# A change to a kernel

A Trainium2 kernel in raw Bass. Each change is traced through the code before it is run; then its result is given, and at the end why.

## The inputs

From the reference program:

~~~python
kernel_name = 'mk_xattn_ffn_d1_seqx_r4_6466b8'
~~~

The reference program's inputs, by name, type and shape:

~~~text
x: float32 [16, 128, 512]
ctx_2048: float32 [16, 128, 512]
L0_xattn_Wq: float32 [512, 512]
L0_xattn_Wk: float32 [128, 512]
L0_xattn_Wv: float32 [128, 512]
L0_xattn_Wfc: float32 [512, 512]
L0_xattn_bfc: float32 [512]
L0_ffn_w_gating: float32 [2, 512, 2048]
L0_ffn_w_linear: float32 [2048, 512]
~~~

## The kernel

This version passes the check below. Parts that the changes do not touch are left out, as marked.

~~~python
from contextlib import ExitStack
import concourse.bass as bass
from concourse import mybir
F32 = mybir.dt.float32
F32R = mybir.dt.float32r
F16 = mybir.dt.float16
BF16 = mybir.dt.bfloat16
FP8 = mybir.dt.float8e4
ALU = mybir.AluOpType
ACT = mybir.ActivationFunctionType
AX_X = mybir.AxisListType.X
P = 128
D = 512
KT = D // P
BATCHES = 16
SEQ = 128
NB = 4
TOK = NB * SEQ
BLOCKS = BATCHES // NB
HEADS, GROUPS, HD = 32, 8, 16
HPG = HEADS // GROUPS
PAIRS = GROUPS // 2
HIDDEN = 2048
HT = HIDDEN // P
# ... lines 25 to 27 left out
TILES = NB * GROUPS
LAG = 3
PBUF = LAG + 1
VPARTS = 3
VW = VPARTS * HD + 1
UHEADS = 2 * HPG
USES = HEADS // UHEADS
CHUNK = 1024
MAX_ROWS = 4
SROWS = 96
W_KV, W_Q, W_FC, W_GATE, W_LIN = 0, 1, 3, 5, 5 + HT
CHUNKS = W_LIN + HT // 2
W_EARLY = 8
# ... lines 41 to 49 stand in the diff
        def sb(name, shape, dt):
            return ctx.enter_context(nc.sbuf_tensor(name, shape, dt))
        def shared(first, second):
            with ExitStack() as inner:
                a = [inner.enter_context(nc.sbuf_tensor(*s)) for s in first]
            b = [ctx.enter_context(nc.sbuf_tensor(*s)) for s in second]
            return a + b
        def sem(name):
            return ctx.enter_context(nc.semaphore(name))
        wk = sb("wk", [P, 2, KT, P], F32R)
        wv = sb("wv", [P, KT, 2, P], F32R)
        wq = sb("wq", [P, 2, KT, D], F32R)
        wfc = sb("wfc", [P, 2, KT, D], F32R)
        wgate8 = sb("wgate8", [P, HT, KT, 2, P], FP8)
# ... lines 64 to 66 left out
        max_sel = sb("max_sel", [P, 2, P], F32)
        half_neg = sb("half_neg", [P, NB], F32)
        stage, act8 = shared([("stage", [P, 2, CHUNK], F32)], [("act8", [P, HT, TOK], FP8)])
        xin = sb("xin", [P, NB, D], F32)
        x1 = sb("x1", [P, NB, D], F32)
        xn2 = sb("xn2", [P, D], F32)
        cin = sb("cin", [P, KT, TOK], F32)
        cq = sb("cq", [P, 2, KT, TOK], F32R)
# ... lines 75 to 77 left out
        khl = sb("khl", [P, 2, TOK], F32R)
        xn, qs = shared([("xn", [P, 2, D], F32)], [("qs", [P, PAIRS, HPG, TOK], F32R)])
        ks = sb("ks", [P, PAIRS, 2, TOK], F32R)
        vt = sb("vt", [P, NB, GROUPS, VW], BF16)
        vhalf, vsum, vrest, gate, ff, prod = shared(
            [("vhalf", [P, NB, P], F32), ("vsum", [P, NB, P], F32), ("vrest", [P, NB, P], F32)],
# ... lines 84 to 90 stand in the diff
        aoT = sb("aoT", [P, 2, KT, P], F32R)
        x2T = sb("x2T", [P, KT, TOK], FP8)
        y = sb("y", [P, D], BF16)
        bn1 = sb("bn1", [P, NB, 6], F32)
        mv1 = sb("mv1", [P, NB, 2], F32)
        var1 = sb("var1", [P, NB], F32)
        rstd1 = sb("rstd1", [P, NB], F32)
        bn2 = sb("bn2", [P, 6], F32)
        mv2 = sb("mv2", [P, 2], F32)
        var2 = sb("var2", [P, 1], F32)
        rstd2 = sb("rstd2", [P, 1], F32)
        bank = [ctx.enter_context(nc.psum_tensor(f"bank{i}", [P, D], F32)) for i in range(8)]
        A, T, O, G = bank[0:2], bank[2:4], bank[4:6], bank[6:8]
        x_in = [sem(f"x_in{b}") for b in range(NB)]
        c_in = sem("c_in")
        w_in = [sem(f"w_in{i}") for i in range(2)]
# ... lines 107 to 113 stand in the diff
        consts = sem("consts")
        w_hi = sem("w_hi")
        w_used = sem("w_used")
        sel_in = sem("sel_in")
        c_hi, c_lo = sem("c_hi"), sem("c_lo")
        stat1, mv1_ok, var1_ok, rstd1_ok, xn_ok = (
            sem("stat1"), sem("mv1_ok"), sem("var1_ok"), sem("rstd1_ok"), sem("xn_ok"))
        xT_done, xT_hi, xT_lo = sem("xT_done"), sem("xT_hi"), sem("xT_lo")
        k_done, k_hi, k_lo = sem("k_done"), sem("k_hi"), sem("k_lo")
        v_done, v_half, v_sum, v_hi, v_rest, v_mid, v_ok = (
            sem("v_done"), sem("v_half"), sem("v_sum"), sem("v_hi"), sem("v_rest"), sem("v_mid"), sem("v_ok"))
        q_done, q_hi, q_lo = sem("q_done"), sem("q_hi"), sem("q_lo")
        xb_ok = sem("xb_ok")
        s_done, max_ok, mhi_ok, mneg_ok, mT_done, mrow_ok = (
            sem("s_done"), sem("max_ok"), sem("mhi_ok"), sem("mneg_ok"), sem("mT_done"), sem("mrow_ok"))
        st_done, p32_ok, phi_ok, plo_ok = sem("st_done"), sem("p32_ok"), sem("phi_ok"), sem("plo_ok")
        pv_done, osum_ok, orec_ok, ao_ok = sem("pv_done"), sem("osum_ok"), sem("orec_ok"), sem("ao_ok")
        aoT_done, aoT_hi, aoT_lo, fc_done = sem("aoT_done"), sem("aoT_hi"), sem("aoT_lo"), sem("fc_done")
        x1_ok, stat2, mv2_ok, var2_ok, rstd2_ok, xn2_ok, x2T_done, x2T_ok = (
            sem("x1_ok"), sem("stat2"), sem("mv2_ok"), sem("var2_ok"), sem("rstd2_ok"), sem("xn2_ok"),
            sem("x2T_done"), sem("x2T_ok"))
        gate_done, ff_done, gate_ok, ff_ok, gelu_ok, prod_ok, act_ok = (
            sem("gate_done"), sem("ff_done"), sem("gate_ok"), sem("ff_ok"), sem("gelu_ok"), sem("prod_ok"),
            sem("act_ok"))
        lin_done, y_ok, out_ok = sem("lin_done"), sem("y_ok"), sem("out_ok")
        def tok(b):
            return slice(b * SEQ, (b + 1) * SEQ)
        def is_first(t):
            return isinstance(t, int) and t == 0
        block = ctx.enter_context(nc.Block())
        @block.sync
        def _(sp):
            def load_chunk(c):
                if c >= 2:
                    sp.wait_ge(w_used, c - 1)
                sp.dma_start(stage[:, c % 2, :], w_d[c]).then_inc(w_in[c % 2], 16)
            def stack_k(t):
                sp.wait_ge(k_lo, t + 1)
                if is_first(t):
                    sp.wait_ge(zeroed, 1)
                for pair in range(PAIRS):
                    for par in range(2):
                        for slot, part in enumerate((0, 0, 1)):
# ... lines 157 to 165 stand in the diff
                                     cq[32 * pair:32 * pair + 32, part, js, :].bitcast(F32)).then_inc(q_stacked, 16)
            def stack_max(t, i):
                sp.wait_ge(mrow_ok, NB * t + i + 1)
# ... lines 169 to 175 stand in the diff
            def next_input(t, i):
                sp.wait_ge(xb_ok, NB * t + i + 1)
# ... lines 178 to 207 stand in the diff
            for c in (W_Q + 1, W_FC, W_FC + 1):
                load_chunk(c)
            moves(0, False)
            with sp.Fori(1, BLOCKS - 1) as t:
                moves(t, False)
            moves(BLOCKS - 1, True)
            for i in range(NB):
                store(BLOCKS - 1, i)
            for i in range(NB):
                sp.wait_ge(stored[i], 16 * BLOCKS)
        @block.tensor
        def _(pe):
            def three(out, a, b, first, last):
                pe.matmul(out, a[1], b[0], start=first, stop=False)
                pe.matmul(out, a[0], b[1], start=False, stop=False)
                return pe.matmul(out, a[0], b[0], start=False, stop=last)
            def project_k(t):
                if is_first(t):
                    pe.wait_ge(w_used, W_KV + 1)
                else:
                    pe.wait_ge(phi_ok, TILES * t)
                for k in range(KT):
                    pe.wait_ge(c_lo, KT * t + k + 1)
                    mm = three(T[0][:, :], [wk[:, p, k, :] for p in range(2)], [cq[:, p, k, :] for p in range(2)],
                               k == 0, k == KT - 1)
                mm.then_inc(k_done, 1)
            def project_v(t):
                if not is_first(t):
                    pe.wait_ge(orec_ok, NB * USES * t)
                for b in range(NB):
                    out = O[b // 2][:, 2 * P * (b % 2):2 * P * (b % 2) + 2 * P]
                    for k in range(KT):
                        for part in (1, 0):
                            mm = pe.matmul(out, cq[:, part, k, tok(b)], wv[:, k, :, :].rearrange("p a n -> p (a n)"),
# ... lines 242 to 244 left out
            def turn_x(t, b):
                pe.wait_ge(xn_ok, NB * t + b + 1)
                if b == 0 and not is_first(t):
                    pe.wait_ge(mrow_ok, NB * t)
                if b >= 2:
                    pe.wait_ge(xT_lo, NB * t + b - 1)
                if is_first(t) and b == 0:
                    pe.wait_ge(consts, 1)
                for k in range(KT):
                    mm = pe.transpose(A[b % 2][:, k * P:(k + 1) * P], xn[:, b % 2, k * P:(k + 1) * P], ident[:, :])
                mm.then_inc(xT_done, 1)
            def project_q(t, j):
                if j == 0:
                    pe.wait_ge(xT_lo, NB * t + NB)
                    if is_first(t):
                        pe.wait_ge(w_used, W_Q + 2)
                if j >= 2:
                    pe.wait_ge(q_lo, HPG * t + j - 1)
                for k in range(KT):
                    mm = three(A[j % 2][:, :], [wq[:, p, k, j * P:(j + 1) * P] for p in range(2)],
                               [xT[:, p, k, :] for p in range(2)], k == 0, k == KT - 1)
                mm.then_inc(q_done, 1)
            def scores(t, i, s):
                pair, j0 = s // 2, 2 * (s % 2)
# ... lines 269 to 281 stand in the diff
                pe.wait_ge(mneg_ok, NB * t + i + 1)
                pe.transpose(A[0][:, 0:P], mneg[:, :].bitcast(F32), ident[:, :]).then_inc(mT_done, 1)
# ... lines 284 to 290 stand in the diff
                    pe.wait_ge(phi_ok, TILES * t + n - 1)
                pe.matmul(T[n % 2][:, :], ks[0:SROWS + MAX_ROWS, g // 2, g % 2, tok(i)],
                          qs[0:SROWS + MAX_ROWS, g // 2, :, tok(i)], start=True, stop=True).then_inc(st_done, 1)
            def weigh_values(t, n):
                i, g = divmod(n, GROUPS)
                m = n // 2
                pe.wait_ge(plo_ok, TILES * t + n + 1)
                if n == 0:
                    pe.wait_ge(v_ok, t + 1)
                if n % 2 == 0 and m >= 2:
                    pe.wait_ge(orec_ok, NB * USES * t + m - 1)
                for j in range(HPG):
                    c = (HPG * (n % 2) + j) * VW
                    out = O[m % 2][:, c:c + VW]
                    pe.matmul(out, plo[:, n % PBUF, tok(j)], vt[:, i, g, :], start=True, stop=False)
                    mm = pe.matmul(out, phi[:, n % PBUF, tok(j)], vt[:, i, g, :], start=False, stop=True)
                mm.then_inc(pv_done, 1)
            def turn_out(t, i):
                pe.wait_ge(ao_ok, USES * (NB * t + i + 1))
# ... lines 310 to 313 left out
                for k in range(KT):
                    mm = pe.transpose(G[1][:, k * P:(k + 1) * P], ao[:, k * P:(k + 1) * P], ident[:, :])
                mm.then_inc(aoT_done, 1)
            def project_out(t, i):
# ... lines 318 to 320 left out
                for k in range(KT):
                    mm = three(G[1][:, :], [aoT[:, p, k, :] for p in range(2)], [wfc[:, p, k, :] for p in range(2)],
                               k == 0, k == KT - 1)
                mm.then_inc(fc_done, 1)
            def turn_x2(t, i):
                pe.wait_ge(xn2_ok, NB * t + i + 1)
                for k in range(KT):
                    mm = pe.transpose(G[1][:, k * P:(k + 1) * P], xn2[:, k * P:(k + 1) * P], ident[:, :])
                mm.then_inc(x2T_done, 1)
            turn = pe.alloc_register("turn")
# ... lines 331 to 335 left out
            def up(f, u):
                count = in_register(HT * f + u if u else NB * (f + 1))
                pe.wait_ge(w_used, W_LIN)
                pe.wait_ge(gate_ok if u else x2T_ok, count)
                for k in range(KT):
                    mm = pe.matmul(G[0][:, :], wgate8[:, u, k, 0, :], x2T[:, k, :], start=k == 0, stop=k == KT - 1)
                mm.then_inc(gate_done, 1)
                if u:
                    pe.wait_ge(w_used, W_LIN)
                    pe.wait_ge(ff_ok, count)
                for k in range(KT):
                    mm = pe.matmul(G[1][:, :], wgate8[:, u, k, 1, :], x2T[:, k, :], start=k == 0, stop=k == KT - 1)
                mm.then_inc(ff_done, 1)
            def down(f, i, lo, hi):
                if lo == hi:
                    return
                if lo == 0:
                    count = in_register(NB * f + i if i else HT * (f + 1))
                    pe.wait_ge(w_used, CHUNKS)
                    pe.wait_ge(y_ok if i else act_ok, count)
                for h in range(lo, hi):
# ... lines 357 to 372 stand in the diff
                for j in range(1, HPG):
                    project_q(t, j)
# ... lines 375 to 408 stand in the diff
            turn_x2(f, NB - 1)
            for u in range(HT):
                up(f, u)
# ... lines 412 to 414 left out
        def _(act):
            def weight_hi(c, pairs):
                act.wait_ge(w_in[c % 2], 16 * (c // 2 + 1))
# ... lines 418 to 429 stand in the diff
                    act.copy(vhalf[:, 2 * h:2 * h + 2, :],
                             O[h][:, :].rearrange("p (b a n) -> p b a n", b=2, a=2)[:, :, 1, :]).then_inc(v_half, 1)
            def values_hi(t):
                act.wait_ge(v_sum, 2 * t + 2)
                act.copy(vt[:, :, :, 0:HD], vsum[:, :, :].rearrange("p b (g d) -> p b g d", g=GROUPS)).then_inc(v_hi, 1)
            def values_mid(t):
                act.wait_ge(v_rest, t + 1)
                act.copy(vt[:, :, :, HD:2 * HD],
# ... lines 438 to 443 stand in the diff
                if not is_first(t):
                    act.wait_ge(k_stacked, 16 * K_MOVES * t)
                act.copy(khl[:, 0, :], T[0][:, :]).then_inc(k_hi, 1)
            def queries_hi(t, j):
                act.wait_ge(q_done, HPG * t + j + 1)
# ... lines 449 to 455 stand in the diff
                    act.wait_ge(plo_ok, TILES * t + n - PBUF + 1)
                act.activation(p32[:, n % PBUF, :], T[n % 2][:, :], ACT.Exp, scale=QUARTER).then_inc(p32_ok, 1)
                if n >= PBUF:
                    act.wait_ge(pv_done, TILES * t + n - PBUF + 1)
                act.activation(phi[:, n % PBUF, :], T[n % 2][:, :], ACT.Exp, scale=QUARTER).then_inc(phi_ok, 1)
            def out_hi(t, i):
                act.wait_ge(aoT_done, NB * t + i + 1)
                act.copy(aoT[:, 0, :, :], G[1][:, :].rearrange("p (k n) -> p k n", k=KT)).then_inc(aoT_hi, 1)
            def x2_out(t, i):
                act.wait_ge(consts, 1)
                act.wait_ge(x2T_done, NB * t + i + 1)
                act.activation(x2T[:, :, tok(i)], G[1][:, :].rearrange("p (k n) -> p k n", k=KT), ACT.Copy,
                               saturate=False).then_inc(x2T_ok, 1)
            def up_out(f, u):
# ... lines 470 to 472 left out
                if u == 0:
                    act.wait_ge(v_ok, f + 2 if not (isinstance(f, int) and f == BLOCKS - 1) else BLOCKS)
                act.copy(gate[:, u % 2, :], G[0][:, :]).then_inc(gate_ok, 1)
                act.wait_ge(ff_done, HT * f + u + 1)
                act.copy(ff[:, u % 2, :], G[1][:, :]).then_inc(ff_ok, 1)
                act.wait_ge(gate_ok, HT * f + u + 1)
                act.activation(gate[:, u % 2, :], gate[:, u % 2, :], ACT.Gelu_apprx_tanh).then_inc(gelu_ok, 1)
            def down_out(f, i):
                act.wait_ge(lin_done, NB * f + i + 1)
# ... lines 482 to 540 stand in the diff
            for u in range(HT):
                up_out(f, u)
            for i in range(NB):
                down_out(f, i)
        @block.vector
        def _(dve):
            def low(dst, src, high):
                return dve.tensor_tensor(dst, src, high.bitcast(F32), ALU.subtract)
            def weight_lo(c, triples):
                dve.wait_ge(w_hi, c + 1)
                for dst, src, high in triples:
                    ins = low(dst, src, high)
                ins.then_inc(w_used, 1)
            def square_lo(c, w, h):
                rows = slice(2 * h, 2 * h + 2)
                weight_lo(c, [(w[:, 1, rows, :], stage[:, c % 2, :].rearrange("p (k n) -> p k n", k=2), w[:, 0, rows, :])])
            def weight_fp8(c):
# ... lines 558 to 563 left out
                dve.tensor_scalar(dst, stage[:, c % 2, :], FP8_MAX, -FP8_MAX, ALU.min, ALU.max,
                                  saturate=False).then_inc(w_used, 1)
            def chunk(c):
                if c < W_GATE:
# ... lines 568 to 590 stand in the diff
                dve.wait_ge(k_hi, t + 1)
                low(khl[:, 1, :], T[0][:, :], khl[:, 0, :]).then_inc(k_lo, 1)
            def values_sum(t):
                for h in range(2):
                    dve.wait_ge(v_half, 2 * t + h + 1)
                    dve.tensor_tensor(vsum[:, 2 * h:2 * h + 2, :],
                                      O[h][:, :].rearrange("p (b a n) -> p b a n", b=2, a=2)[:, :, 0, :],
                                      vhalf[:, 2 * h:2 * h + 2, :], ALU.add).then_inc(v_sum, 1)
            def xT_low(t, b):
                dve.wait_ge(xT_hi, NB * t + b + 1)
                low(xT[:, 1, :, tok(b)], A[b % 2][:, :].rearrange("p (k n) -> p k n", k=KT),
                    xT[:, 0, :, tok(b)]).then_inc(xT_lo, 1)
            def queries_lo(t, j):
                dve.wait_ge(q_hi, HPG * t + j + 1)
                low(cq[:, 1, j, :], A[j % 2][:, :], cq[:, 0, j, :]).then_inc(q_lo, 1)
            def maxima(t, i, s):
# ... lines 607 to 613 stand in the diff
                dve.wait_ge(max_ok, TILES * t + GROUPS * (i + 1))
                dve.tensor_scalar(mneg[:, 0:HEADS], flat, NEG, None, ALU.mult).then_inc(mhi_ok, 1)
# ... lines 616 to 630 stand in the diff
                dve.tensor_tensor(ao[:, u * P:(u + 1) * P].rearrange("p (h d) -> p h d", h=UHEADS),
                                  osum[:, b, :].rearrange("p (h d) -> p h d", h=UHEADS),
                                  orec[:, b, :].rearrange("p (h o) -> p h o", o=1).broadcast_to([P, UHEADS, HD]),
                                  ALU.mult).then_inc(ao_ok, 1)
            def out_lo(t, i):
                dve.wait_ge(aoT_hi, NB * t + i + 1)
                low(aoT[:, 1, :, :], G[1][:, :].rearrange("p (k n) -> p k n", k=KT), aoT[:, 0, :, :]).then_inc(aoT_lo, 1)
            def residual(t, i):
# ... lines 639 to 643 left out
                dve.wait_ge(consts, 1)
# ... lines 645 to 659 left out
                dve.wait_ge(prod_ok, HT * f + u + 1)
                dve.tensor_scalar(act8[:, u, :], prod[:, u % 2, :], FP8_MAX, -FP8_MAX, ALU.min, ALU.max,
                                  saturate=False).then_inc(act_ok, 1)
# ... lines 663 to 696 stand in the diff
                    for c in range(W_FC, W_EARLY):
                        chunk(c)
                for u in range(HT):
                    if not first:
# ... lines 701 to 724 stand in the diff
                        finish(t - 1, i - 1)
                    if g == 5 and 1 <= i < NB:
                        out_lo(t, i - 1)
                    if g == 7 and 1 <= i < NB:
# ... lines 729 to 740 stand in the diff
            norm2_apply(f, NB - 1)
            for u in range(HT):
# ... lines 743 to 749 left out
        def _(pool):
            def rstd(dst, var, n):
                return pool.tensor_tensor(dst, var, half_neg[:, 0:n], ALU.pow)
            def norm_rstd(t, b):
                pool.wait_ge(var1_ok, NB * t + b + 1)
                rstd(rstd1[:, b:b + 1], var1[:, b:b + 1], 1).then_inc(rstd1_ok, 1)
# ... lines 756 to 758 left out
            def values_parts(t):
                def part(n):
                    return vt[:, :, :, n * HD:(n + 1) * HD]
                rest = vrest[:, :, :].rearrange("p b (g d) -> p b g d", g=GROUPS)
                pool.wait_ge(v_hi, t + 1)
                pool.tensor_tensor(rest, vsum[:, :, :].rearrange("p b (g d) -> p b g d", g=GROUPS), part(0),
# ... lines 765 to 767 left out
            def weights_lo(t, n):
                pool.wait_ge(phi_ok, TILES * t + n + 1)
                pool.tensor_tensor(plo[:, n % PBUF, :], p32[:, n % PBUF, :], phi[:, n % PBUF, :],
                                   ALU.subtract).then_inc(plo_ok, 1)
            def add_bias(t, i):
                if is_first(t):
                    pool.wait_ge(x_in[i], 16)
# ... lines 775 to 787 stand in the diff
                    if n < TILES:
                        weights_lo(t, n)
                    if g == 5 and 1 <= i < NB:
# ... lines 791 to 796 stand in the diff
            pool.memset(mneg[:, :].bitcast(F32), 0.0)
            pool.memset(vt[:, :, :, VW - 1:VW], 1.0)
# ... lines 799 to 803 left out
            rows = max_sel[SROWS:P, :, :]
# ... lines 805 to 807 left out
            pool.affine_select(out=rows, in_=rows, compare_op=ALU.not_equal, fill=1.0, base=-2,
                               pattern=[[-1, 2], [0, P]], channel_multiplier=1).then_inc(consts, 1)
# ... lines 810 to 818 stand in the diff
    import concourse.bacc as bacc
    from concourse.bass_utils import run_bass_kernel_spmd
    def host(name):
        return np.asarray(inputs[name])
    x = host("x").reshape(BLOCKS, NB, SEQ, D)
    ctx = host("ctx_2048").reshape(BLOCKS, TOK, KT, P).transpose(0, 3, 2, 1)
    wk = host("L0_xattn_Wk").T.reshape(KT, P, P).transpose(1, 0, 2)
    wv = host("L0_xattn_Wv").T.reshape(KT, P, P).transpose(1, 0, 2)
    wq = host("L0_xattn_Wq").reshape(GROUPS, HPG, HD, KT, P).transpose(4, 3, 1, 0, 2)
    wfc = host("L0_xattn_Wfc").T.reshape(KT, P, D).transpose(1, 0, 2)
# ... lines 829 to 845 left out
~~~

## The check

Each version is built for the chip and then run in the instruction-level simulator with its race detector on. The run must end, and the outputs must be finite and agree with the reference within bounds. A version can fail by a data race, a semaphore race, a deadlock, NaN or inf, wrong values, a read of memory that it has not written, or a refusal by the build. The simulator fills memory that was never written with NaN and refuses most reads of bytes that still belong to an earlier tile. The race detector takes semaphore waits and drains, with what follows from them, as order. Queue order serves between TensorE's matmuls and transposes, except in the row-tile case below; on another engine it does not order a compute instruction's write after an earlier compute instruction's read, whatever the distance. It also counts as data races, when nothing orders them, two engines on one PSUM bank and 32-partition quadrant, reads included; two matmuls from different row tiles of one tiling mode into one bank and quadrant; and two Pool instructions in which different Q7 cores both read or both write the same 16 partitions, the cores being counted from each operand's start partition. A wait on an engine's compute instruction covers its earlier compute instructions. Most reads of SBUF or PSUM bytes last written under another tensor's name are refused, padding included.

## Change 1, to the kernel above

~~~diff
--- before.py
+++ after.py
@@ -41,9 +41,11 @@
 LIN_PIECES = [(0, 0), (0, 2), (2, 4), (4, 6), (6, 8), (8, 11), (11, 14), (14, 16)]
 SLOTS = TILES + LAG + 1
 K_MOVES = PAIRS * 2 * 3
-Q_MOVES = 2 * PAIRS * 3
-SCORES_AFTER = [5, 6, 7, 8]
-MAX_AFTER = 11
+Q_MOVES = PAIRS * 3
+SCORES_BESIDE = {3: [(0, 0), (0, 1)], 4: [(0, 2), (0, 3)], 5: [(0, 4), (0, 5)], 6: [(0, 6), (0, 7)],
+                 8: [(1, 0)], 9: [(1, 1)], 10: [(1, 2)], 11: [(1, 3)], 12: [(1, 4)], 13: [(1, 5)],
+                 14: [(1, 6)], 15: [(1, 7)]}
+MAX_BESIDE = 8
 def xattn_ffn_kernel(nc, x_d, ctx_d, w_d, bfc_d, out_d):
     ctx = ExitStack()
     with ctx:
@@ -84,7 +86,7 @@
             [("gate", [P, 2, TOK], BF16), ("ff", [P, 2, TOK], BF16), ("prod", [P, 2, TOK], BF16)])
         mx = sb("mx", [P, 2, PAIRS, HPG], F32)
         mneg = sb("mneg", [P, P], F32R)
-        mrow = sb("mrow", [64, P], F32R)
+        mrow = sb("mrow", [64, 2, P], F32R)
         osum = sb("osum", [P, 2, P], F32)
         orec = sb("orec", [P, 2, UHEADS], F32)
         ao = sb("ao", [P, D], F32)
@@ -107,7 +109,7 @@
         b_in = sem("b_in")
         k_stacked = sem("k_stacked")
         q_stacked = sem("q_stacked")
-        m_stacked = sem("m_stacked")
+        m_stacked = [sem(f"m_stacked{i}") for i in range(2)]
         stored = [sem(f"stored{b}") for b in range(NB)]
         zeroed = sem("zeroed")
         filled = sem("filled")
@@ -157,9 +159,8 @@
                             src, dst = 32 * pair + HD * par, 32 * slot + HD * par
                             sp.dma_start(ks[dst:dst + HD, pair, par, :].bitcast(F32),
                                          khl[src:src + HD, part, :].bitcast(F32)).then_inc(k_stacked, 16)
-            def stack_q(t, half):
-                js = slice(2 * half, 2 * half + 2)
-                sp.wait_ge(q_lo, HPG * t + 2 * half + 2)
+            def stack_q(t, js):
+                sp.wait_ge(q_lo, HPG * t + js.stop)
                 for pair in range(PAIRS):
                     for slot, part in enumerate((0, 1, 0)):
                         sp.dma_start(qs[32 * slot:32 * slot + 32, pair, js, :].bitcast(F32),
@@ -169,7 +170,7 @@
                 n = PAIRS * HPG
                 for r in range(MAX_ROWS):
                     sp.dma_start(qs[SROWS + r:SROWS + r + 1, :, :, tok(i)].rearrange("o a j k -> o (a j) k").bitcast(F32),
-                                 mrow[r * n:(r + 1) * n, :].bitcast(F32)).then_inc(m_stacked, 16)
+                                 mrow[r * n:(r + 1) * n, i % 2, :].bitcast(F32)).then_inc(m_stacked[i % 2], 16)
             def store(f, i):
                 sp.wait_ge(out_ok, NB * f + i + 1)
                 sp.dma_start(out_d[f, i], x1[:, i, :]).then_inc(stored[i], 16)
@@ -178,30 +179,39 @@
                 sp.dma_start(xin[:, i, :], x_d[t + 1, i]).then_inc(x_in[i], 16)
             def moves(t, last):
                 first = is_first(t)
+                if not last:
+                    sp.wait_ge(c_lo, KT * (t + 1))
+                    sp.dma_start(cin[:, :, :], ctx_d[t + 1]).then_inc(c_in, 16)
                 stack_k(t)
-                if not last:
-                    sp.dma_start(cin[:, :, :], ctx_d[t + 1]).then_inc(c_in, 16)
-                stack_q(t, 0)
-                stack_q(t, 1)
-                if first:
+                if first:
+                    stack_q(t, slice(0, HPG // 2))
+                    stack_q(t, slice(HPG // 2, HPG))
                     for c in range(W_FC + 2, W_EARLY):
                         load_chunk(c)
+                else:
+                    stack_q(t, slice(0, HPG))
                 stack_max(t, 0)
+                if not first:
+                    stack_max(t, 1)
                 for n in range(SLOTS):
                     i, g = divmod(n, GROUPS)
                     if first and W_EARLY + n < CHUNKS:
                         load_chunk(W_EARLY + n)
+                    if first and n == 2:
+                        stack_max(t, 1)
+                    if g == 2 and 1 <= i < NB - 1:
+                        stack_max(t, i + 1)
                     if g == 2 and i and not first:
                         store(t - 1, i - 1)
-                    if g == 6 and i + 1 < NB:
-                        stack_max(t, i + 1)
                     if g == 6 and i and not last:
                         next_input(t, i - 1)
                 if not last:
                     next_input(t, NB - 1)
+            for b in range(2):
+                sp.dma_start(xin[:, b, :], x_d[0, b]).then_inc(x_in[b], 16)
             load_chunk(W_KV)
             sp.dma_start(cin[:, :, :], ctx_d[0]).then_inc(c_in, 16)
-            for b in range(NB):
+            for b in range(2, NB):
                 sp.dma_start(xin[:, b, :], x_d[0, b]).then_inc(x_in[b], 16)
             load_chunk(W_Q)
             sp.dma_start(bias[:, :], bfc_d.partition_broadcast(P)).then_inc(b_in, 16)
@@ -269,13 +279,13 @@
                 n = GROUPS * i + s
                 if n == 0:
                     pe.wait_ge(k_stacked, 16 * K_MOVES * (t + 1))
-                    pe.wait_ge(q_stacked, 16 * Q_MOVES * (t + 1))
+                    pe.wait_ge(q_stacked, 16 * Q_MOVES * (t + 2))
                 if n >= 2:
                     pe.wait_ge(max_ok, TILES * t + n - 1)
-                if i and s == 0:
+                if i and s == 1:
                     pe.wait_ge(mrow_ok, NB * t + i)
                 for j in range(2):
-                    mm = pe.matmul(A[s % 2][:, 2 * SEQ * j:2 * SEQ * (j + 1)], qs[0:SROWS, pair, j0 + j, tok(i)],
+                    mm = pe.matmul(A[(s + 1) % 2][:, 2 * SEQ * j:2 * SEQ * (j + 1)], qs[0:SROWS, pair, j0 + j, tok(i)],
                                    ks[0:SROWS, pair, :, tok(i)], start=True, stop=True)
                 mm.then_inc(s_done, 1)
             def turn_max(t, i):
@@ -284,7 +294,7 @@
             def scores_t(t, n):
                 i, g = divmod(n, GROUPS)
                 if g == 0:
-                    pe.wait_ge(m_stacked, 16 * MAX_ROWS * (NB * t + i + 1))
+                    pe.wait_ge(m_stacked[i % 2], 16 * MAX_ROWS * (NB // 2 * t + i // 2 + 1))
                     if is_first(t) and i == 0:
                         pe.wait_ge(sel_in, 1)
                 if n >= 2:
@@ -357,16 +367,19 @@
                     mm = pe.matmul(G[0][:, :], act8[:, h, tok(i)], wlin8[:, h, :], start=h == 0, stop=h == HT - 1)
                 if hi == HT:
                     mm.then_inc(lin_done, 1)
-            def step(t):
+            def step(t, last):
                 first = is_first(t)
+                if first:
+                    turn_x(t, 0)
+                    turn_x(t, 1)
                 project_k(t)
                 if not first:
                     turn_out(t - 1, NB - 1)
                 project_v(t)
+                turn_x(t, 2)
                 if not first:
                     project_out(t - 1, NB - 1)
-                for b in range(NB):
-                    turn_x(t, b)
+                turn_x(t, 3)
                 project_q(t, 0)
                 if not first:
                     turn_x2(t - 1, NB - 1)
@@ -375,34 +388,36 @@
                 for u in range(HT):
                     if not first:
                         up(t - 1, u)
-                    if u in SCORES_AFTER:
-                        s = 2 * SCORES_AFTER.index(u)
-                        scores(t, 0, s)
-                        scores(t, 0, s + 1)
-                    if u == MAX_AFTER:
+                    if u == MAX_BESIDE:
                         turn_max(t, 0)
+                    for i, s in SCORES_BESIDE.get(u, []):
+                        scores(t, i, s)
                 for n in range(SLOTS):
                     i, g = divmod(n, GROUPS)
-                    if g < 4 and i + 1 < NB:
-                        scores(t, i + 1, 2 * g)
-                        scores(t, i + 1, 2 * g + 1)
+                    if g == 0 and i + 1 < NB:
+                        turn_max(t, i + 1)
+                    if i + 2 < NB:
+                        scores(t, i + 2, g)
                     if n < TILES:
                         scores_t(t, n)
                     if not first and n < TILES:
                         down(t - 1, i, *LIN_PIECES[g])
                     if 0 <= n - LAG < TILES:
                         weigh_values(t, n - LAG)
-                    if g == 5 and i + 1 < NB:
-                        turn_max(t, i + 1)
                     if g == 4 and 1 <= i < NB:
                         turn_out(t, i - 1)
                     if g == 6 and 1 <= i < NB:
                         project_out(t, i - 1)
                     if g == 1 and i >= 2:
                         turn_x2(t, i - 2)
-            step(0)
-            with pe.Fori(1, BLOCKS) as t:
-                step(t)
+                    if n == TILES + 2 and not last:
+                        turn_x(t + 1, 0)
+                if not last:
+                    turn_x(t + 1, 1)
+            step(0, False)
+            with pe.Fori(1, BLOCKS - 1) as t:
+                step(t, False)
+            step(BLOCKS - 1, True)
             f = BLOCKS - 1
             turn_out(f, NB - 1)
             project_out(f, NB - 1)
@@ -418,12 +433,12 @@
                 for dst, src in pairs:
                     ins = act.copy(dst, src)
                 ins.then_inc(w_hi, 1)
-            def context_hi(t):
-                act.wait_ge(c_in, 16 * (t + 1))
-                if not is_first(t):
-                    act.wait_ge(q_stacked, 16 * Q_MOVES * t)
-                for k in range(KT):
-                    act.copy(cq[:, 0, k, :], cin[:, k, :]).then_inc(c_hi, 1)
+            def context_hi(t, k):
+                if k == 0:
+                    act.wait_ge(c_in, 16 * (t + 1))
+                    if not is_first(t):
+                        act.wait_ge(q_stacked, 16 * Q_MOVES * (t + 1))
+                act.copy(cq[:, 0, k, :], cin[:, k, :]).then_inc(c_hi, 1)
             def values_half(t):
                 for h in range(2):
                     act.wait_ge(v_done, 2 * t + h + 1)
@@ -438,6 +453,8 @@
                          vrest[:, :, :].rearrange("p b (g d) -> p b g d", g=GROUPS)).then_inc(v_mid, 1)
             def xT_high(t, b):
                 act.wait_ge(xT_done, NB * t + b + 1)
+                if b == 0 and not is_first(t):
+                    act.wait_ge(pv_done, TILES * t)
                 act.copy(xT[:, 0, :, tok(b)], A[b % 2][:, :].rearrange("p (k n) -> p k n", k=KT)).then_inc(xT_hi, 1)
             def keys_hi(t):
                 act.wait_ge(k_done, t + 1)
@@ -449,7 +466,7 @@
                 act.copy(cq[:, 0, j, :], A[j % 2][:, :]).then_inc(q_hi, 1)
             def max_rows(t, i):
                 act.wait_ge(mT_done, NB * t + i + 1)
-                act.copy(mrow[:, :], A[0][0:64, 0:P]).then_inc(mrow_ok, 1)
+                act.copy(mrow[:, i % 2, :], A[0][0:64, 0:P]).then_inc(mrow_ok, 1)
             def weights(t, n):
                 act.wait_ge(st_done, TILES * t + n + 1)
                 if n >= PBUF:
@@ -482,59 +499,69 @@
                 if i:
                     act.wait_ge(out_ok, NB * f + i)
                 act.copy(y[:, :], G[0][:, :]).then_inc(y_ok, 1)
-            def step(t):
+            def select_rows():
+                act.wait_ge(consts, 1)
+                act.wait_ge(zeroed, 1)
+                for pair in range(PAIRS):
+                    for b in range(NB):
+                        ins = act.copy(ks[SROWS:P, pair, :, tok(b)], max_sel[SROWS:P, :, :])
+                ins.then_inc(sel_in, 1)
+            def square_hi(c, w, h):
+                weight_hi(c, [(w[:, 0, 2 * h:2 * h + 2, :], stage[:, c % 2, :].rearrange("p (k n) -> p k n", k=2))])
+            def step(t, last):
                 first = is_first(t)
-                context_hi(t)
+                if first:
+                    for k in range(KT):
+                        context_hi(t, k)
+                xT_high(t, 0)
+                xT_high(t, 1)
+                if first:
+                    square_hi(W_Q, wq, 0)
+                    square_hi(W_Q + 1, wq, 1)
+                keys_hi(t)
                 if not first:
                     out_hi(t - 1, NB - 1)
-                if first:
-                    for c in range(2):
-                        ks_ = slice(2 * c, 2 * c + 2)
-                        weight_hi(W_Q + c, [(wq[:, 0, ks_, :], stage[:, (W_Q + c) % 2, :].rearrange("p (k n) -> p k n", k=2))])
-                keys_hi(t)
                 values_half(t)
-                for b in range(NB):
-                    xT_high(t, b)
+                xT_high(t, 2)
+                xT_high(t, 3)
                 values_hi(t)
                 values_mid(t)
+                if first:
+                    select_rows()
                 queries_hi(t, 0)
                 if not first:
                     x2_out(t - 1, NB - 1)
                 for j in range(1, HPG):
                     queries_hi(t, j)
                 if first:
-                    for c in range(2):
-                        ks_ = slice(2 * c, 2 * c + 2)
-                        weight_hi(W_FC + c, [(wfc[:, 0, ks_, :], stage[:, (W_FC + c) % 2, :].rearrange("p (k n) -> p k n", k=2))])
+                    square_hi(W_FC, wfc, 0)
+                    square_hi(W_FC + 1, wfc, 1)
                 for u in range(HT):
                     if not first:
                         up_out(t - 1, u)
-                    if u == MAX_AFTER:
+                    if u == MAX_BESIDE:
                         max_rows(t, 0)
                 for n in range(SLOTS):
                     i, g = divmod(n, GROUPS)
+                    if g == 0 and i + 1 < NB:
+                        max_rows(t, i + 1)
                     if g == 0 and i and not first:
                         down_out(t - 1, i - 1)
                     if n < TILES:
                         weights(t, n)
-                    if g == 5 and i + 1 < NB:
-                        max_rows(t, i + 1)
                     if g == 4 and 1 <= i < NB:
                         out_hi(t, i - 1)
                     if g == 1 and i >= 2:
                         x2_out(t, i - 2)
+                    if TILES - KT <= n < TILES and not last:
+                        context_hi(t + 1, n - TILES + KT)
             half = KT * P
             weight_hi(W_KV, [(wk[:, 0, :, :], stage[:, 0, 0:half].rearrange("p (k n) -> p k n", k=KT)),
                              (wv[:, :, 0, :], stage[:, 0, half:2 * half].rearrange("p (k n) -> p k n", k=KT))])
-            act.wait_ge(consts, 1)
-            act.wait_ge(zeroed, 1)
-            for pair in range(PAIRS):
-                for b in range(NB):
-                    ins = act.copy(ks[SROWS:P, pair, :, tok(b)], max_sel[SROWS:P, :, :])
-            ins.then_inc(sel_in, 1)
-            step(0)
-            with act.Fori(1, BLOCKS) as t:
-                step(t)
+            step(0, False)
+            with act.Fori(1, BLOCKS - 1) as t:
+                step(t, False)
+            step(BLOCKS - 1, True)
             f = BLOCKS - 1
             out_hi(f, NB - 1)
             x2_out(f, NB - 1)
@@ -568,23 +595,28 @@
                     square_lo(c, wfc, c - W_FC)
                 else:
                     weight_fp8(c)
-            def context_lo(t):
-                for k in range(KT):
-                    dve.wait_ge(c_hi, KT * t + k + 1)
-                    low(cq[:, 1, k, :], cin[:, k, :], cq[:, 0, k, :]).then_inc(c_lo, 1)
+            def context_lo(t, k):
+                dve.wait_ge(c_hi, KT * t + k + 1)
+                low(cq[:, 1, k, :], cin[:, k, :], cq[:, 0, k, :]).then_inc(c_lo, 1)
+            turn = dve.alloc_register("turn")
             def norm_stats(t, b):
+                count = NB * t + b + 1
                 dve.wait_ge(x_in[b], 16 * (t + 1))
                 dve.bn_stats(bn1[:, b, :], xin[:, b, :]).then_inc(stat1, 1)
-            def norm_var(t, b):
+                if not isinstance(count, int):
+                    dve.reg_mov(turn, count)
+                    count = turn
                 dve.wait_ge(consts, 1)
-                dve.wait_ge(stat1, NB * t + b + 1)
+                dve.wait_ge(stat1, count)
                 dve.bn_aggr(mv1[:, b, :], bn1[:, b, :]).then_inc(mv1_ok, 1)
-                dve.wait_ge(mv1_ok, NB * t + b + 1)
+                dve.wait_ge(mv1_ok, count)
                 dve.tensor_scalar(var1[:, b:b + 1], mv1[:, b, 1:2], EPS, None, ALU.add).then_inc(var1_ok, 1)
             def norm_apply(t, b):
                 dve.wait_ge(rstd1_ok, NB * t + b + 1)
                 if b >= 2:
                     dve.wait_ge(xT_done, NB * t + b - 1)
+                elif b == 0 and not is_first(t):
+                    dve.wait_ge(st_done, TILES * t)
                 dve.tensor_scalar(xn[:, b % 2, :], xin[:, b, :], mv1[:, b, 0:1], rstd1[:, b:b + 1],
                                   ALU.subtract, ALU.mult).then_inc(xn_ok, 1)
             def keys_lo(t):
@@ -607,7 +639,7 @@
                 pair, j0 = s // 2, 2 * (s % 2)
                 dve.wait_ge(s_done, TILES * t + GROUPS * i + s + 1)
                 dve.tensor_reduce(mx[:, :, pair, j0:j0 + 2].rearrange("p a j -> p j a"),
-                                  A[s % 2][:, :].rearrange("p (j a k) -> p j a k", j=2, a=2),
+                                  A[(s + 1) % 2][:, :].rearrange("p (j a k) -> p j a k", j=2, a=2),
                                   AX_X, ALU.max).then_inc(max_ok, 1)
             def negated(t, i):
                 flat = mx[:, :, :, :].rearrange("p a r j -> p (a r j)")
@@ -616,15 +648,17 @@
                 dve.wait_ge(mhi_ok, NB * t + i + 1)
                 dve.scalar_tensor_tensor(mneg[:, HEADS:2 * HEADS], flat, NEG, mneg[:, 0:HEADS].bitcast(F32),
                                          ALU.mult, ALU.subtract).then_inc(mneg_ok, 1)
-            def divide(t, m):
-                i, u = divmod(m, USES)
+            def sums(t, m):
                 b = m % 2
-                o = O[m % 2][:, 0:UHEADS * VW].rearrange("p (h c) -> p h c", h=UHEADS)
+                o = O[b][:, 0:UHEADS * VW].rearrange("p (h c) -> p h c", h=UHEADS)
                 dve.wait_ge(pv_done, TILES * t + 2 * m + 2)
                 dve.tensor_reduce(osum[:, b, :].rearrange("p (h d) -> p h d", h=UHEADS),
                                   o[:, :, 0:VPARTS * HD].rearrange("p h (a d) -> p h d a", a=VPARTS),
                                   AX_X, ALU.add).then_inc(osum_ok, 1)
                 dve.reciprocal(orec[:, b, :].rearrange("p (h o) -> p h o", o=1), o[:, :, VW - 1:VW]).then_inc(orec_ok, 1)
+            def divide(t, m):
+                i, u = divmod(m, USES)
+                b = m % 2
                 if u == 0 and not (is_first(t) and i == 0):
                     dve.wait_ge(aoT_done, NB * t + i)
                 dve.wait_ge(orec_ok, NB * USES * t + m + 1)
@@ -663,34 +697,35 @@
             def finish(f, i):
                 dve.wait_ge(y_ok, NB * f + i + 1)
                 dve.tensor_tensor(x1[:, i, :], x1[:, i, :], y[:, :], ALU.add).then_inc(out_ok, 1)
-            def step(t):
+            def step(t, last):
                 first = is_first(t)
-                context_lo(t)
+                if first:
+                    for b in range(2):
+                        norm_stats(t, b)
+                    for b in range(2):
+                        norm_apply(t, b)
+                    keys_values_lo()
+                    for k in range(KT):
+                        context_lo(t, k)
+                xT_low(t, 0)
+                xT_low(t, 1)
                 if first:
                     square_lo(W_Q, wq, 0)
                     square_lo(W_Q + 1, wq, 1)
-                else:
+                keys_lo(t)
+                if not first:
                     out_lo(t - 1, NB - 1)
-                for b in range(NB - 1):
-                    norm_stats(t, b)
-                for b in range(NB - 1):
-                    norm_var(t, b)
-                keys_lo(t)
-                norm_apply(t, 0)
-                norm_apply(t, 1)
+                norm_stats(t, 2)
+                norm_apply(t, 2)
                 values_sum(t)
+                xT_low(t, 2)
                 if not first:
                     residual(t - 1, NB - 1)
-                xT_low(t, 0)
-                norm_apply(t, 2)
-                norm_stats(t, NB - 1)
-                norm_var(t, NB - 1)
-                xT_low(t, 1)
-                xT_low(t, 2)
-                norm_apply(t, NB - 1)
+                norm_stats(t, 3)
+                norm_apply(t, 3)
                 if not first:
                     norm2_apply(t - 1, NB - 1)
-                xT_low(t, NB - 1)
+                xT_low(t, 3)
                 for j in range(HPG):
                     queries_lo(t, j)
                 if first:
@@ -701,24 +736,24 @@
                         product(t - 1, u)
                         if u:
                             act_fp8(t - 1, u - 1)
-                    if u in SCORES_AFTER:
-                        s = 2 * SCORES_AFTER.index(u)
-                        maxima(t, 0, s)
-                        maxima(t, 0, s + 1)
-                        if s + 2 == GROUPS:
-                            negated(t, 0)
+                    for i, s in SCORES_BESIDE.get(u, []):
+                        maxima(t, i, s)
+                        if s == GROUPS - 1:
+                            negated(t, i)
                 if not first:
                     act_fp8(t - 1, HT - 1)
                 for n in range(SLOTS):
                     i, g = divmod(n, GROUPS)
-                    if g < 4 and i + 1 < NB:
-                        maxima(t, i + 1, 2 * g)
-                        maxima(t, i + 1, 2 * g + 1)
                     m, odd = divmod(n - LAG - 2, 2)
-                    if not odd and 0 <= m < NB * USES:
+                    dividing = not odd and 0 <= m < NB * USES
+                    if dividing:
+                        sums(t, m)
+                    if i + 2 < NB:
+                        maxima(t, i + 2, g)
+                    if dividing:
                         divide(t, m)
-                    if g == 3 and i + 1 < NB:
-                        negated(t, i + 1)
+                    if g == GROUPS - 1 and i + 2 < NB:
+                        negated(t, i + 2)
                     if first and W_EARLY + n < CHUNKS:
                         chunk(W_EARLY + n)
                     if g == 1 and i and not first:
@@ -729,12 +764,21 @@
                         residual(t, i - 1)
                     if g == 0 and i >= 2:
                         norm2_apply(t, i - 2)
+                    if not last:
+                        if n in (22, 30):
+                            norm_stats(t + 1, (n - 22) // 8)
+                        if TILES - KT <= n < TILES:
+                            context_lo(t + 1, n - TILES + KT)
+                        if n in (TILES, TILES + 2):
+                            norm_apply(t + 1, (n - TILES) // 2)
             half = KT * P
             kv = [stage[:, 0, h * half:(h + 1) * half].rearrange("p (k n) -> p k n", k=KT) for h in range(2)]
-            weight_lo(W_KV, [(wk[:, 1, :, :], kv[0], wk[:, 0, :, :]), (wv[:, :, 1, :], kv[1], wv[:, :, 0, :])])
-            step(0)
-            with dve.Fori(1, BLOCKS) as t:
-                step(t)
+            def keys_values_lo():
+                weight_lo(W_KV, [(wk[:, 1, :, :], kv[0], wk[:, 0, :, :]), (wv[:, :, 1, :], kv[1], wv[:, :, 0, :])])
+            step(0, False)
+            with dve.Fori(1, BLOCKS - 1) as t:
+                step(t, False)
+            step(BLOCKS - 1, True)
             f = BLOCKS - 1
             out_lo(f, NB - 1)
             residual(f, NB - 1)
@@ -775,13 +819,15 @@
                 else:
                     pool.wait_ge(stored[i], 16 * t)
                 pool.tensor_tensor(x1[:, i, :], xin[:, i, :], bias[:, :], ALU.add).then_inc(xb_ok, 1)
-            def step(t):
+            def step(t, last):
                 first = is_first(t)
-                for b in range(NB - 1):
-                    norm_rstd(t, b)
+                if first:
+                    norm_rstd(t, 0)
+                    norm_rstd(t, 1)
+                norm_rstd(t, 2)
                 if not first:
                     norm2_rstd(t - 1, NB - 1)
-                norm_rstd(t, NB - 1)
+                norm_rstd(t, 3)
                 values_parts(t)
                 for n in range(SLOTS):
                     i, g = divmod(n, GROUPS)
@@ -791,6 +837,8 @@
                         add_bias(t, i - 1)
                     if g == 7 and 1 <= i < NB:
                         norm2_rstd(t, i - 1)
+                    if n in (22, 30) and not last:
+                        norm_rstd(t + 1, (n - 22) // 8)
                 add_bias(t, NB - 1)
             pool.memset(ident[:, :], 0.0).then_inc(filled, 1)
             pool.memset(max_sel[:, :, :], 0.0).then_inc(filled, 1)
@@ -810,9 +858,10 @@
             pool.wait_ge(consts, 1)
             pool.memset(ks[:, :, :, :].bitcast(F32), 0.0).then_inc(zeroed, 1)
             pool.wait_ge(b_in, 16)
-            step(0)
-            with pool.Fori(1, BLOCKS) as t:
-                step(t)
+            step(0, False)
+            with pool.Fori(1, BLOCKS - 1) as t:
+                step(t, False)
+            step(BLOCKS - 1, True)
             norm2_rstd(BLOCKS - 1, NB - 1)
 def kernel(**inputs):
     import numpy as np
~~~

### Trace

1. Hunks in order.
- Constants: `Q_MOVES` 24 to 12; `SCORES_BESIDE`, `MAX_BESIDE` replace the old schedule.
- `mrow` becomes `[64, 2, P]`; `m_stacked` becomes two semaphores.
- SP: `stack_q` takes a slice, `cin` loads before `stack_k`, `stack_max` and first inputs move.
- PE: `scores` swaps A banks and its `mrow_ok` wait moves to s==1; `turn_x(t+1, 0/1)` moves into step t; scores run two rows ahead.
- ACT: `context_hi` per k, in slots 28..31; `xT_high` gains a `pv_done` wait; `select_rows` moves.
- DVE: norm stats and var merge with register `turn`; `norm_apply` gains an `st_done` wait; `divide` splits into `sums` and `divide`; `context_lo` moves to the tail.
- Pool: two `norm_rstd` move a step ahead. All loops become `Fori(1, BLOCKS - 1)` plus a last unrolled step.

2. `q_stacked`. Step 0 calls `stack_q` twice, 4*3 moves each: 24 = 12*2. Later steps add 12. After step t there are 12*(t+2). PE waits `16 * Q_MOVES * (t + 2)`; `context_hi(t)` waits `(t + 1)`, which is step t-1 complete. For t=1: 24 moves, 384. Both match.

3. `m_stacked[i % 2]`. Each parity gets two groups of four per step; waits are 64*(2t + i//2 + 1). Could groups (t,0) and (t,2) be in flight together? `stack_max(t,2)` waits `mrow_ok` 4t+3, from `max_rows(t,2)`, from `turn_max(t,2)` at PE slot 8; PE passed the group-0 wait at slot 0. Group 3 starts from slot 16, after the group-1 wait at slot 8. The same chain frees `mrow[:, i % 2]` for reuse; across steps, PE's waits at slots 16 and 24 do it.

4. A banks. Even s uses A[1], odd s A[0]; `turn_max` writes `A[0][:, 0:P]`. `scores(t,1,0)` at u=8 follows `turn_max(t,0)` but uses A[1], so it does not meet `max_rows`. `scores(t,1,1)` at u=9 waits `mrow_ok` 4t+1. Before `turn_max`, the last A[0] reader `maxima(...,7)` is covered by `mneg_ok`. Banks two tiles apart are covered by `max_ok, TILES * t + n - 1`. No collision of ACT, DVE and PE remains here.

5. Do `mx` and `mneg`, still single, suffer a same-engine write after read? `maxima(t,1,0)` writes `mx` after `negated(t,0)` read it. It waits `s_done` of `scores(t,1,0)`, issued after `turn_max(t,0)`, which waited `mneg_ok`. At slots 0 and 8 `turn_max` also precedes the first scores of the next row. `negated(t,i+1)` rewrites `mneg` after later `s_done` values, and a wait on PE covers its earlier transpose.

6. xn over qs. xn is 4096 bytes per partition at the base of qs, so `norm_apply(t+1,0)` at slot 32 overwrites pair 0, j 0 and 1. The line `dve.wait_ge(st_done, TILES * t)`, called with t+1, is 32(t+1): all `scores_t` and earlier `scores` of step t are done. Block b=1 follows that wait on DVE. `stack_q` rewrites all 96 rows, pairs and js after `q_lo`, which follows the transposes; `stack_max` rewrites rows 96..99 for each `tok(i)` before it is read. No stale name is read.

7. xT. Lines 75 to 77, its allocation, are left out. The new `pv_done, TILES * t` wait holds back its ACT write until every value matmul of the prior step is done, and `weigh_values(31)` precedes `turn_x(t+1,0)` in slot 34. `xT_low` follows `xT_hi`.

8. cin and cq. The next cin load waits `c_lo` KT*(t+1), so both readers are finished. `context_hi(t+1)` overwrites queries only after `q_stacked` 16*12*(t+2). `context_lo` follows `c_hi`; `project_k` waits each `c_lo`. Query writes follow `q_done`, behind `project_v`. The single `c_in` has one load in flight.

9. `sums` and `divide`. `osum[b]` is rewritten two m later. `divide(m)` waits `orec_ok` m+1, which covers earlier DVE work including `divide(m-1)`; hence `sums(m+1)` has its slot free. The maxima in between touch other tensors. O banks return to PE by `orec_ok`, counts unchanged.

10. Deadlock at start. SP: xin 0,1; W_KV; cin; xin 2,3; W_Q; bias; then W_Q+1 (`w_used` 1), W_FC (2), W_FC+1 (3). DVE needs `rstd1_ok`, Pool needs `b_in`, already issued. `keys_values_lo` needs `w_hi` 1, ACT's first work. `square_lo` needs xT of blocks 0 and 1, whose transposes need only xn and `consts`. ACT follows the same order. `keys_values_lo` is defined before the call of `step(0)`.

11. Deadlock, slots. PE slot 8 needs `negated(t,2)`, DVE slot 7, which needs `weigh_values(3)`, PE slot 6. `scores_t(8)` needs `stack_max(t,1)`: SP slot 2 in step 0, upfront otherwise, from ACT slot 0. Slot 16 needs SP slot 10, from ACT slot 8. Step-0 chunk 18 at SP slot 10 needs `w_used` 17, DVE slot 8. Every edge points backward.

12. Deadlock, tail. `norm_stats(t+1,0)` at 22 needs `next_input(t,0)` at SP 14 and `add_bias` at Pool 13; block 1 needs slots 22 and 21. DVE 28 needs ACT 28, behind `out_hi`, behind PE 28, behind `divide(11)` at DVE 27. `norm_apply` at 32 needs PE 31; PE 34 needs DVE 32; `sums(15)` at 35 needs PE 34. At the next step's head PE, ACT and DVE agree: k, out, v, x2, fc, x3, q. Pool's `norm2_rstd` before `norm_rstd(3)` matches DVE's `residual` before `norm_stats(3)`. No cycle found.

13. Normalisation reuse. Stats come in order 0,1,2,3, so counts `NB * t + b + 1` hold across steps. `mv1`, `bn1` and `rstd1` of a block were last read a step earlier, with many waits between. `turn` is rewritten only after its waits have been issued on one queue; the Trainium skill does not say how a register operand builds.

14. Space. Printed tensors, with lines 64 to 66 taken from their uses as 10752 and 75 to 77 as one 16 KiB region, come to 57344 + 8192 + 3600 + 8192*4 + 2048 + 16384*2 + 4096 + 32768 + 16384 + 3136 + 6144 + 128 + 512 + 1024 + 1088 + 2048 + 4096 + 2048 + 1024 + 200 = 211416 bytes. Against about 212,800 that leaves about 1,400; the added 512 fits, subject to the unseen lines.

15. `select_rows` now runs after `values_mid`, still behind `consts` and `zeroed`. It writes ks rows 96..127, disjoint from `stack_k`'s 0..95; PE waits `sel_in` before the first `scores_t`.

16. Weighing: no fault was found. The riskiest new access is the early xn write over qs, closed by `dve.wait_ge(st_done, TILES * t)`. What is left is build risk from space and registers. The forecast is a pass.

Verdict before the run: it passes the check (chance of passing: 83 in 100).

### Result

The version passed the check.

## Why change 1 passed

A near version failed with a data race:

~~~text
RaceCondition: Single-core race (core 0)
WRITE(mrow) without proper synchronization with prior op READ(mrow) that updates m_stacked to 16, but this WRITE only waited on m_stacked >= 0. The prior op is SDMA packets on HWDGE queue of SP (qSPDynamicHW) engines 0,1,2,3,4,5,6,7,8,9,10,11,12,13,14,15 (#63 on engine 0).
Prior Instruction I-127 :  SP DMACopy wait:S[mrow_ok]>=1 out=[dt.float32@qs_set+786432:[[8192, 1], [512, 16], [1, 128]]] in=[dt.float32@mrow_set:[[128, 16], [1, 1], [1, 128]]] queue=qSPDynamicHW mode=Copy oob_is_err=True cce_op=AluOpType.bypass single_packet=False ant_dge_precooked=False  update:S[m_stacked]+=16
[cut]
~~~

From that version to this one (the hunks that bear on the fault; one other is left out):

~~~diff
--- before.py
+++ after.py
@@ -87,5 +87,5 @@
         mx = sb("mx", [P, 2, PAIRS, HPG], F32)
         mneg = sb("mneg", [P, P], F32R)
-        mrow = sb("mrow", [64, P], F32R)
+        mrow = sb("mrow", [64, 2, P], F32R)
         osum = sb("osum", [P, 2, P], F32)
         orec = sb("orec", [P, 2, UHEADS], F32)
@@ -110,5 +110,5 @@
         k_stacked = sem("k_stacked")
         q_stacked = sem("q_stacked")
-        m_stacked = sem("m_stacked")
+        m_stacked = [sem(f"m_stacked{i}") for i in range(2)]
         stored = [sem(f"stored{b}") for b in range(NB)]
         zeroed = sem("zeroed")
@@ -171,5 +171,5 @@
                 for r in range(MAX_ROWS):
                     sp.dma_start(qs[SROWS + r:SROWS + r + 1, :, :, tok(i)].rearrange("o a j k -> o (a j) k").bitcast(F32),
-                                 mrow[r * n:(r + 1) * n, :].bitcast(F32)).then_inc(m_stacked, 16)
+                                 mrow[r * n:(r + 1) * n, i % 2, :].bitcast(F32)).then_inc(m_stacked[i % 2], 16)
             def store(f, i):
                 sp.wait_ge(out_ok, NB * f + i + 1)
@@ -295,5 +295,5 @@
                 i, g = divmod(n, GROUPS)
                 if g == 0:
-                    pe.wait_ge(m_stacked, 16 * MAX_ROWS * (NB * t + i + 1))
+                    pe.wait_ge(m_stacked[i % 2], 16 * MAX_ROWS * (NB // 2 * t + i // 2 + 1))
                     if is_first(t) and i == 0:
                         pe.wait_ge(sel_in, 1)
@@ -467,5 +467,5 @@
             def max_rows(t, i):
                 act.wait_ge(mT_done, NB * t + i + 1)
-                act.copy(mrow[:, :], A[0][0:64, 0:P]).then_inc(mrow_ok, 1)
+                act.copy(mrow[:, i % 2, :], A[0][0:64, 0:P]).then_inc(mrow_ok, 1)
             def weights(t, n):
                 act.wait_ge(st_done, TILES * t + n + 1)
~~~

The easiest place to break is `mrow`. `turn_max(t, 1)` now stands at PE slot 0 ahead of `scores_t(t, 0)`, so `max_rows(t, 1)` can write while the four moves of `stack_max(t, 0)` still read.

The near version had one `mrow`. Its message reports a write against the SP read with `wait:S[mrow_ok]>=1`, which is group 0. The writer "only waited on m_stacked >= 0", so nothing ordered it; it is likely `max_rows(0, 1)`.

Here `act.copy(mrow[:, i % 2, :], ...)` puts group 1 in the other half. A half is reused two groups later: `max_rows(t, 2)` waits `mT_done` from PE slot 8, after PE passed `m_stacked[0]` at slot 0. Group 3 follows the slot 8 wait on `m_stacked[1]`, and the next step's groups 0 and 1 follow the waits at slots 16 and 24.

Groups 0 and 1 can now be in flight together, so the semaphore is split too. The Trainium skill's DMA page asks for one semaphore per in-flight slot, since a later DMA's increments can fill an earlier count. Two halves with one semaphore: not run.

In the kernel before the change, `turn_max` at g == 5 came after the `m_stacked` wait at g == 0, which protected the single buffer.

The deciding rule, that a compute write needs a semaphore path from another engine's earlier DMA read of the same bytes, comes from the check and the message.

On a chip. No chip run of this version is shown, and a pass in the simulator leaves that open.

The trace in hindsight. The forecast was right. Step 3 decided it: it traced the reuse of both `mrow` halves through PE's waits at slots 0, 8, 16 and 24, which is the danger the near version's run shows. The last step ranked the early `xn` write as riskiest instead; its closing line does hold.

Step 1 is false in "All loops become `Fori(1, BLOCKS - 1)`": SP already had that loop, so four of the five changed. Step 6 is false in that `norm_apply(t+1,0)` overwrites j 0 and 1: it writes `xn[:, 0, :]`, 2048 bytes, which is j 0 alone, and block 1 overwrites j 1 at slot 34; the wait it cites covers both.

Step 14 assumed sizes for left-out lines; its sum of 211416 recounts and already holds the 1024-byte `mrow`. Step 7 had no sight of `xT`'s allocation. The pass settles the doubt about space for the build, and that the simulator met no deadlock.

To carry over. When a change moves a producer ahead of the wait that used to free its single staging buffer, either put a new wait ahead of the producer, as for `cin` here, or check that the buffer and its DMA semaphore are both split by in-flight slot, and trace which wait frees each half before its next write.
